# A change to a kernel

A Trainium2 kernel in raw Bass. Each change is traced through the code before it is run; then its result is given, and at the end why.

## The inputs

The reference program's inputs, by name, type and shape:

~~~text
x: float32 [32, 64, 256]
ctx_2048: float32 [32, 64, 256]
mask_1xSxS2_ff0: float32 [1, 64, 64]
L0_attn_Wq: float32 [256, 256]
L0_attn_Wk: float32 [256, 128]
L0_attn_Wv: float32 [256, 128]
L0_attn_Wo: float32 [256, 256]
L0_attn_lam_q1: float32 [8]
L0_attn_lam_k1: float32 [8]
L0_attn_lam_q2: float32 [8]
L0_attn_lam_k2: float32 [8]
L0_attn_g: float32 [16]
L0_xattn_W: float32 [64, 64]
L0_ffn_select_weight: float32 [8, 256, 8]
L0_ffn_select_mean_diff: float32 [8, 256]
L0_ffn_imp_center: float32 [8]
L0_ffn_imp_slope: float32 [8]
L0_ffn_lora_update: float32 [8, 256, 8]
L0_ffn_lora_degen: float32 [8, 256, 8]
L0_ffn_bias_w: float32 [8, 256]
L0_ffn_debias_w: float32 [8, 256]
L1_attn_A_log: float32 [32]
L1_attn_D: float32 [32]
L1_attn_B_w: float32 [64, 256]
L1_attn_B_b: float32 [64]
L1_attn_C_w: float32 [64, 256]
L1_attn_C_b: float32 [64]
L1_attn_dt_w: float32 [32, 256]
L1_attn_dt_b: float32 [32]
L1_attn_out_w: float32 [256, 256]
L1_attn_out_b: float32 [256]
L1_xattn_Wq: float32 [256, 2048]
L1_xattn_bq: float32 [2048]
L1_xattn_Wk: float32 [256, 512]
L1_xattn_bk: float32 [512]
L1_xattn_Wv: float32 [256, 512]
L1_xattn_bv: float32 [512]
L1_xattn_Wo: float32 [2048, 256]
L1_xattn_qn_w: float32 [128]
L1_xattn_kn_w: float32 [128]
L1_ffn_Wg: float32 [8, 256, 256]
L1_ffn_Wu: float32 [8, 256, 256]
L1_ffn_Wd: float32 [8, 256, 256]
L1_ffn_Ga: float32 [2, 256, 64]
L1_ffn_Gb: float32 [2, 64, 256]
L1_ffn_Ua: float32 [2, 256, 64]
L1_ffn_Ub: float32 [2, 64, 256]
L1_ffn_Da: float32 [2, 256, 64]
L1_ffn_Db: float32 [2, 64, 256]
L1_ffn_Wr: float32 [256, 8]
L1_ffn_temperature: float32 [1]
~~~

## The kernel

This version passes the check below. Parts that the changes do not touch are left out, as marked.

~~~python
import math
from contextlib import ExitStack
import numpy as np
import concourse.bass as bass
from concourse import mybir
F32 = mybir.dt.float32
F32R = mybir.dt.float32r
BF16 = mybir.dt.bfloat16
ALU = mybir.AluOpType
ACT = mybir.ActivationFunctionType
AX = mybir.AxisListType
P = 128
BATCH, SEQ, E = 32, 64, 256
TILES = BATCH * SEQ // P
PAIRS = TILES // 2
KC = E // P
# ... lines 17 to 20 left out
class Core:
    def __init__(self, nc, ctx, dram):
        self.nc, self.ctx, self.dram = nc, ctx, dram
        self.psum = ctx.enter_context(nc.psum_tensor("psum", [P, 8, 512], F32))
        self.x = self.sb("x", [P, TILES, E])
        self.row_stats = self.sb("row_stats", [P, TILES, 6])
        self.ident = self.sb("ident", [P, P])
        self.semaphores = []
    def sb(self, name, shape, dtype=F32):
        return self.ctx.enter_context(self.nc.sbuf_tensor(name, shape, dtype))
    def sem(self, name):
        self.semaphores.append(self.nc.alloc_semaphore(name=name))
        return self.semaphores[-1]
# ... lines 34 to 44 left out
        sb = lambda name, shape: scope.enter_context(nc.sbuf_tensor(f"{stage}_{name}", shape, F32))
        self.core = core
# ... lines 47 to 72 left out
    def normalise(self, out, t):
        return self.core.nc.vector.tensor_scalar(
            out, self.core.x[:, t, :], self.mean[:, bass.ts(t, 1)], self.rstd[:, bass.ts(t, 1)],
            ALU.subtract, ALU.mult)
# ... lines 77 to 82 left out
    stats_done = core.sem("first_stats_done")
# ... lines 84 to 107 left out
D_DV = 2 * D_HD
LAMBDA_INIT = 0.8 - 0.6 * math.exp(-0.3 * 12)
RMS_EPS = 1e-6
def differential_attention(core):
    nc, dram, ps, ident = core.nc, core.dram, core.psum, core.ident
    with ExitStack() as scope:
        sb = lambda name, shape, dt=F32: scope.enter_context(nc.sbuf_tensor(f"da_{name}", shape, dt))
        sem = lambda name: core.sem(f"da_{name}")
        ln = RowNorm(core, "da", scope)
# ... lines 117 to 127 left out
        xn, xT = sb("xn", [P, E]), sb("xT", [P, E])
# ... lines 129 to 141 left out
        loaded = sem("loaded")
        consts_set, lam_ready, lam_dots, lam_exps, wo_scaled, lam_steps = (
            sem(n) for n in ("consts_set", "lam_ready", "lam_dots", "lam_exps", "wo_scaled", "lam_steps"))
        xn_ready, xT_psum, xT_ready, projected, v_kept, rot_parts, rot_ready, values_ready, keys_ready = (
            sem(n) for n in ("xn_ready", "xT_psum", "xT_ready", "projected", "v_kept", "rot_parts", "rot_ready", "values_ready", "keys_ready"))
        scored, top_raw, top_ready, shifted, exp_done, probsT_psum, probsT_ready = (
            core.sems("da_" + n, 2) for n in ("scored", "top_raw", "top_ready", "shifted", "exp_done", "probsT_psum", "probsT_ready"))
        heads_psum, headsT_ready, heads_rows, inv_ready, inv_lam, parts_ready, attn_ready, squares_ready, square_sums = (
            sem(n) for n in ("heads_psum", "headsT_ready", "heads_rows", "inv_ready", "inv_lam", "parts_ready", "attn_ready", "squares_ready", "square_sums"))
        rms_logs, rms_ready, scaled_ready, attnT_psum, attnT_ready, out_psum, x_ready, stats_done = (
            sem(n) for n in ("rms_logs", "rms_ready", "scaled_ready", "attnT_psum", "attnT_ready", "out_psum", "x_ready", "stats_done"))
        LOADS = 9 * 16
        block = scope.enter_context(nc.Block())
        def pipeline(eng, turn):
            first, last = 1, TILES - 3
            for t in range(-3, first):
                turn(t, lambda k: 0 <= k < TILES)
            with eng.Fori(first, last) as t:
                turn(t, lambda k: True)
            for t in range(last, TILES + 1):
                turn(t, lambda k: 0 <= k < TILES)
        def started(t, first):
            return not isinstance(t, int) or t >= first
# ... lines 165 to 180 left out
            def turn(t, valid):
                if valid(t):
                    pool.wait_ge(v_kept, t + 1)
                    if started(t, 1):
                        pool.wait_ge(heads_psum, 2 * t)
                    if started(t, -1) and valid(t + 1):
                        pool.wait_ge(keys_ready, t + 2)
                    for half in range(2):
                        rows = slice(64 * half, 64 * half + 64)
                        done = nc.gpsimd.tensor_copy(values[rows, :, :, half * 17:half * 17 + D_DV],
                                                     kept[rows, t].rearrange("p b (h d) -> p b h d", d=D_DV))
                    done.then_inc(values_ready, 1)
                if valid(t + 2):
                    pool.wait_ge(rot_ready, t + 3)
                    if valid(t):
                        pool.wait_ge(values_ready, t + 1)
                    nc.gpsimd.tensor_tensor(
                        keys[:], rot[:, None, 2 * P:3 * P].to_broadcast([P, D_HEADS, P]),
                        head_mask[:, :, None].to_broadcast([P, D_HEADS, P]), ALU.mult).then_inc(keys_ready, 1)
# ... lines 200 to 247 left out
        def _(dve):
# ... lines 249 to 263 left out
            by_head = lambda a: a.rearrange("p (h d) -> p h d", d=D_DV)
            scores = [ps[:, 2 + 2 * r:4 + 2 * r, :].rearrange("p b (h s) -> p (b h) s", s=SEQ) for r in range(2)]
            heads = ps[:, 6:8, :].rearrange("p r (g c) -> p r g c", c=64)
            sums = [heads[:, r, :, 0:34].rearrange("p g (h d) -> p g h d", d=17)[:, :, :, D_DV] for r in range(2)]
# ... lines 268 to 424 left out
PARTS = 3
# ... lines 426 to 428 left out
RING = 3
V_COLS = 32
SELU_SCALE, SELU_ALPHA = 1.0507009873554805, 1.6732632423543772
def feature_attention(core):
    nc, dram, ps, ident = core.nc, core.dram, core.psum, core.ident
    with ExitStack() as scope:
        sb = lambda name, shape, dt=F32: scope.enter_context(nc.sbuf_tensor(f"fa_{name}", shape, dt))
        sem = lambda name: core.sem(f"fa_{name}")
        ln = RowNorm(core, "fa", scope)
        ident_bf = sb("ident_bf", [P, P], BF16)
        w_out = sb("w_out", [P, P])
        rows = sb("rows", [P, E])
# ... lines 441 to 458 left out
        loaded, padded, consts_set, cleared_values, scaled_rstd = (sem(n) for n in ("loaded", "padded", "consts_set", "cleared_values", "scaled_rstd"))
# ... lines 460 to 465 left out
        scored, exp_done, mixed_done, mixedT_ready, mixed_rows, inv_ready, mixed_ready = (
            sem(n) for n in ("scored", "exp_done", "mixed_done", "mixedT_ready", "mixed_rows", "inv_ready", "mixed_ready"))
        mixed_turned, mixed_c_ready, projected, channels_read = (sem(n) for n in ("mixed_turned", "mixed_c_ready", "projected", "channels_read"))
        exp_below_ready, selu_parts, selu_ready, selu_sum, x_ready, stats_done = (
            sem(n) for n in ("exp_below_ready", "selu_parts", "selu_ready", "selu_sum", "x_ready", "stats_done"))
        LOADS, STORES = 2 * PARTS * 16, 2 * PARTS * 16
        block = scope.enter_context(nc.Block())
        def pipeline(eng, turn):
            first, last = 1, TILES - RING
            exists = lambda k: 0 <= k < TILES
            for t in range(-RING, first):
                turn(t, lambda d: (t + d) % RING, lambda d: (t + d) // RING, exists)
            with eng.Fori(0, (last - first) // RING) as i:
                for r in range(RING):
                    turn(RING * i + (first + r), lambda d: (first + r + d) % RING, lambda d: i + (first + r + d) // RING, lambda k: True)
            for t in range(last, TILES + 1):
                turn(t, lambda d: (t + d) % RING, lambda d: (t + d) // RING, exists)
        assert (TILES - RING - 1) % RING == 0
        def started(t, first):
            return not isinstance(t, int) or t >= first
# ... lines 486 to 512 left out
            def turn(t, ring, rounds, valid):
                if valid(t + 3):
                    if started(t, 0):
                        sp.wait_ge(values_psum, t + 1)
                    load_context(t + 3, ring(3))
                if valid(t):
                    max_to_stack(t, ring(0), 1)
                if valid(t + 2):
                    load(t, ring(2), rounds(2))
                if valid(t + 3):
                    store(t, ring(3))
                if valid(t + 1):
                    max_to_stack(t + 1, ring(1), 0)
# ... lines 526 to 548 left out
            def turn(t, ring, rounds, valid):
                if valid(t + 3) and started(t, -2):
                    dve.wait_ge(split_done, t + 3)
                    ln.normalise(rows[:], t + 3).then_inc(rows_ready, 1)
                for b in range(2):
                    for g in range(4):
                        if valid(t + 1):
                            maximum(t + 1, b, 2 * g)
                            maximum(t + 1, b, 2 * g + 1)
                        if g == 1 and b == 0 and valid(t - 1):
                            divide(t - 1, 1)
                        if g == 1 and b == 1 and valid(t):
                            divide(t, 0)
                if valid(t - 1):
                    dve.wait_ge(x_ready, t)
                    nc.vector.bn_stats(core.row_stats[:, t - 1, :], core.x[:, t - 1, :]).then_inc(stats_done, 1)
# ... lines 565 to 668 left out
            def turn(t, ring, rounds, valid):
                if valid(t + 3):
                    split(t + 3, ring(3))
                if valid(t + 1):
                    split_max(t + 1, 0)
                if valid(t - 1):
                    pool.wait_ge(selu_ready, t)
                    nc.gpsimd.tensor_tensor(selu[:], above[:], negative[:], ALU.add).then_inc(selu_sum, 1)
                    pool.wait_ge(selu_sum, t)
                    nc.gpsimd.tensor_tensor(core.x[:, t - 1, :], core.x[:, t - 1, :], selu[:], ALU.add).then_inc(x_ready, 1)
                if valid(t + 1):
                    split_max(t + 1, 1)
# ... lines 681 to 785 left out
F_N, F_S, F_H = 8, 8, 8
# ... lines 787 to 790 left out
WIDE = 4
EXP_LIMIT = 87.0
def selected_update(core):
    nc, dram, ps, ident = core.nc, core.dram, core.psum, core.ident
    with ExitStack() as scope:
        sb = lambda name, shape, dt=F32: scope.enter_context(nc.sbuf_tensor(f"ff_{name}", shape, dt))
        sem = lambda name: core.sem(f"ff_{name}")
        ln = RowNorm(core, "ff", scope)
# ... lines 799 to 801 left out
        center, slope, first = sb("center", [P, F_N]), sb("slope", [P, F_N]), sb("first", [P, F_N])
        ones = sb("ones", [P, P])
        shift_parts, shift = sb("shift_parts", [P, KC, F_IN]), sb("shift", [P, F_IN])
        xn, xT = sb("xn", [P, WIDE, E]), sb("xT", [P, WIDE, E])
# ... lines 806 to 812 left out
        loaded, zeroed, shift_step, shift_psum, shift_ready = (sem(n) for n in ("loaded", "zeroed", "shift_step", "shift_psum", "shift_ready"))
        xn_ready, xT_psum, xT_ready, projected, proj_ready = (sem(n) for n in ("xn_ready", "xT_psum", "xT_ready", "projected", "proj_ready"))
        squares_ready, gate_step, z_ready, gate_exp, hot_ready = (sem(n) for n in ("squares_ready", "gate_step", "z_ready", "gate_exp", "hot_ready"))
        chosen_ready, bias_ready, turned, chosenT_ready, moved_ready, back, x_ready, stats_done = (
            sem(n) for n in ("chosen_ready", "bias_ready", "turned", "chosenT_ready", "moved_ready", "back", "x_ready", "stats_done"))
        LOADS = 6 * 16
# ... lines 819 to 856 left out
        def _(dve):
            ln.on_vector(dve)
            nc.vector.memset(ones[:], 1.0).then_inc(shift_step, 1)
            dve.wait_ge(loaded, LOADS)
            for c in range(KC):
                mean = w_in[:, c, F_MEAN:F_MEAN + F_N]
                nc.vector.tensor_tensor(by_update(shift_parts[:, c, 0:F_SEL], F_S), by_update(w_in[:, c, 0:F_SEL], F_S),
                                        mean[:, :, None].to_broadcast([P, F_N, F_S]), ALU.mult).then_inc(shift_step, 1)
                nc.vector.scalar_tensor_tensor(shift_parts[:, c, F_MEAN:F_MEAN + F_N], mean, 0.5, mean, ALU.mult, ALU.mult).then_inc(shift_step, 1)
                nc.vector.tensor_tensor(by_update(shift_parts[:, c, F_UPD_AT:], F_H), by_update(w_in[:, c, F_UPD_AT:], F_H),
                                        debias[:, c, :, None].to_broadcast([P, F_N, F_H]), ALU.mult).then_inc(shift_step, 1)
            dve.wait_ge(ln.ready, 1)
            dve.wait_ge(shift_ready, 1)
            with dve.Fori(0, TILES // WIDE) as i:
                for u in range(WIDE):
                    ln.normalise(xn[:, u], WIDE * i + u).then_inc(xn_ready, 1)
                for u in range(WIDE):
                    t = WIDE * i + u
                    dve.wait_ge(projected, t + 1)
                    nc.vector.tensor_tensor(proj[:, t, :], ps[:, WIDE + u, 0:F_IN], shift[:], ALU.subtract).then_inc(proj_ready, 1)
            across = lambda a: a[:, :, None].to_broadcast([P, TILES, F_N])
            every = lambda a: a[:, None, :].to_broadcast([P, TILES, F_N])
            nc.vector.tensor_tensor(length[:], ln.rstd[:], ln.rstd[:], ALU.mult).then_inc(gate_step, 1)
            dve.wait_ge(gate_step, 1)
            nc.vector.scalar_tensor_tensor(length[:], length[:], float(E), ln.var[:], ALU.mult, ALU.mult).then_inc(gate_step, 1)
# ... lines 882 to 906 left out
            nc.vector.tensor_tensor(gate[:], gate[:], every(first), ALU.mult).then_inc(gate_step, 1)
            nc.vector.tensor_tensor(keep[:], keep[:], ln.rstd[:], ALU.mult).then_inc(gate_step, 1)
            dve.wait_ge(gate_step, 15)
            nc.vector.tensor_reduce(pick[:], gate[:], AX.X, ALU.max).then_inc(gate_step, 1)
            nc.vector.tensor_tensor(move[:], ln.mean[:], keep[:], ALU.mult).then_inc(gate_step, 1)
# ... lines 912 to 918 left out
            with dve.Fori(0, TILES // WIDE) as i:
                for u in range(WIDE):
                    t = WIDE * i + u
                    nc.vector.tensor_tensor(by_update(chosen[:, u, 0:F_UPD], F_H), by_update(proj[:, t, F_UPD_AT:], F_H),
                                            hot[:, t, :, None].to_broadcast([P, F_N, F_H]), ALU.mult).then_inc(chosen_ready, 1)
# ... lines 924 to 927 left out
                for u in range(WIDE):
# ... lines 929 to 931 left out
                    nc.vector.tensor_tensor(core.x[:, t, :], moved[:, u], ps[:, WIDE + u, 0:E], ALU.add).then_inc(x_ready, 1)
                for u in range(WIDE):
                    t = WIDE * i + u
                    dve.wait_ge(x_ready, t + 1)
                    nc.vector.bn_stats(core.row_stats[:, t, :], core.x[:, t, :]).then_inc(stats_done, 1)
            dve.wait_ge(stats_done, TILES)
        @block.tensor
        def _(pe):
            pe.wait_ge(loaded, LOADS)
# ... lines 941 to 945 left out
            with pe.Fori(0, TILES // WIDE) as i:
                for u in range(WIDE):
                    pe.wait_ge(xn_ready, WIDE * i + u + 1)
                    for c in range(KC):
                        done = nc.tensor.transpose(ps[:, u, c * P:(c + 1) * P], xn[:, u, c * P:(c + 1) * P], ident[:])
                    done.then_inc(xT_psum, 1)
                for u in range(WIDE):
                    pe.wait_ge(xT_ready, WIDE * i + u + 1)
                    for c in range(KC):
                        done = nc.tensor.matmul(ps[:, WIDE + u, 0:F_IN], xT[:, u, c * P:(c + 1) * P], w_in[:, c],
                                                start=(c == 0), stop=(c == KC - 1))
                    done.then_inc(projected, 1)
            with pe.Fori(0, TILES // WIDE) as i:
                for u in range(WIDE):
                    pe.wait_ge(chosen_ready, WIDE * i + u + 1)
                    pe.wait_ge(bias_ready, WIDE * i + u + 1)
                    nc.tensor.transpose(ps[0:F_ROWS, u, 0:P], chosen[:, u], ident[:]).then_inc(turned, 1)
                for u in range(WIDE):
                    pe.wait_ge(chosenT_ready, WIDE * i + u + 1)
                    nc.tensor.matmul(ps[:, WIDE + u, 0:E], chosenT[0:F_ROWS, u], w_back[0:F_ROWS], start=True, stop=True).then_inc(back, 1)
S_HEADS, S_STATE = 32, 64
S_HD = E // S_HEADS
LEVELS = SEQ.bit_length() - 1
def state_space(core):
    nc, dram, ps, ident = core.nc, core.dram, core.psum, core.ident
    with ExitStack() as scope:
        sb = lambda name, shape, dt=F32: scope.enter_context(nc.sbuf_tensor(f"ss_{name}", shape, dt))
        sem = lambda name: core.sem(f"ss_{name}")
        ln = RowNorm(core, "ss", scope)
        w_bc = sb("w_bc", [P, KC, 2 * S_STATE])
        w_dt, w_out = sb("w_dt", [P, KC, S_HEADS]), sb("w_out", [P, KC, E])
        bias_bc = sb("bias_bc", [S_STATE, 2])
# ... lines 978 to 1005 stand in the diff
            for out, src in ((w_bc[:], chunked(dram["ss_w_bc"])), (w_dt[:], chunked(dram["ss_w_dt"])), (w_out[:], chunked(dram["ss_w_out"])),
                             (bias_bc[:], dram["ss_bias_bc"]), (bias_dt[:], dram["ss_bias_dt"]), (skip[:], dram["ss_skip"]),
                             (rate[:], dram["ss_A_log"]), (bias_out[:], dram["ss_bias_out"]), (spans[:], dram["ss_spans"]),
                             (pairs[:], dram["ss_pairs"])):
                sp.dma_start(out, src).then_inc(loaded, 16)
# ... lines 1011 to 1050 stand in the diff
            nc.scalar.activation(dt_tail[:], dt_tail[:], ACT.Ln, bias=1.0).then_inc(tail_log, 1)
# ... lines 1052 to 1072 stand in the diff
            dve.wait_ge(tail_log, 1)
            nc.vector.scalar_tensor_tensor(dt[:], dt[:], 0.0, dt_tail[:], ALU.max, ALU.add).then_inc(soft_step, 1)
            dve.wait_ge(soft_step, 2)
            dve.wait_ge(rate_ready, 1)
            nc.vector.scalar_tensor_tensor(dA[:], dt[:], -1.0, every(rate), ALU.mult, ALU.mult).then_inc(dA_ready, 1)
            dve.wait_ge(scores_ready, TILES)
            nc.vector.tensor_tensor(same[:], scoresT[:], ident[:, None, :].to_broadcast([P, TILES, P]), ALU.mult).then_inc(own_step, 1)
            dve.wait_ge(own_step, 1)
            nc.vector.tensor_reduce(same_dot[:], same[:], AX.X, ALU.add).then_inc(own_step, 1)
            dve.wait_ge(own_step, 2)
# ... lines 1083 to 1160 stand in the diff
G_CHUNK = Q_COLS // G_KV
def three_passes(nc, out, lhsT, rhs, start, stop):
    for k, (i, j) in enumerate(((0, 0), (1, 0), (0, 1))):
        done = nc.tensor.matmul(out, lhsT[i], rhs[j], start=start and k == 0, stop=stop and k == 2)
    return done
def grouped_attention(core):
    nc, dram, ps, ident = core.nc, core.dram, core.psum, core.ident
    with ExitStack() as scope:
        sb = lambda name, shape, dt=F32: scope.enter_context(nc.sbuf_tensor(f"ga_{name}", shape, dt))
        sem = lambda name: core.sem(f"ga_{name}")
        ln = RowNorm(core, "ga", scope)
        raw = sb("raw", [P, KC * Q_COLS])
        w_q_high, w_q_low = sb("w_q_high", [P, KC, Q_COLS], F32R), sb("w_q_low", [P, KC, Q_COLS], F32R)
        w_o_high, w_o_low = sb("w_o_high", [P, G_HEADS, E], F32R), sb("w_o_low", [P, G_HEADS, E], F32R)
        w_k, w_v = sb("w_k", [P, KC, KV_COLS]), sb("w_v", [P, KC, KV_COLS])
        bias_q, bias_v, bias_k = sb("bias_q", [P, Q_COLS]), sb("bias_v", [P, KV_COLS]), sb("bias_k", [P, G_KV])
        gain_q, gain_k, gain = sb("gain_q", [P, 1]), sb("gain_k", [P, 1]), sb("gain", [P, 1])
        mask = sb("mask", [P, SEQ])
        ones, rms_eps = sb("ones", [P, P]), sb("rms_eps", [P, 1])
        xn, ctxT_k, ctxT_v = sb("xn", [P, E]), sb("ctxT_k", [P, KC, P]), sb("ctxT_v", [P, KC, P])
        xT_high, xT_low = sb("xT_high", [P, E], F32R), sb("xT_low", [P, E], F32R)
        q, squares, q_scaled = sb("q", [P, Q_COLS]), sb("squares", [P, Q_COLS]), sb("q_scaled", [P, Q_COLS])
# ... lines 1183 to 1186 left out
        scoresT = sb("scoresT", [P, G_HEADS * SEQ])
# ... lines 1188 to 1191 left out
        loaded, w_q_loaded, w_o_loaded, consts_set, zeroed = (sem(n) for n in ("loaded", "w_q_loaded", "w_o_loaded", "consts_set", "zeroed"))
        w_q_highs, w_q_split, w_o_highs, w_o_split = (sem(n) for n in ("w_q_highs", "w_q_split", "w_o_highs", "w_o_split"))
        ctx_k_ready, ctx_v_ready, xn_ready, xT_psum, xT_highs, xT_ready = (
            sem(n) for n in ("ctx_k_ready", "ctx_v_ready", "xn_ready", "xT_psum", "xT_highs", "xT_ready"))
# ... lines 1196 to 1199 left out
        scored, scoresT_ready, turned, masked, top_ready, shifted, exp_done, totals, inv_ready, probs_ready = (
            sem(n) for n in ("scored", "scoresT_ready", "turned", "masked", "top_ready", "shifted", "exp_done", "totals", "inv_ready", "probs_ready"))
        probsT_psum, probsT_ready, mixed_psum, mixed_highs, mixed_lows, out_psum, x_ready, stats_done = (
            sem(n) for n in ("probsT_psum", "probsT_ready", "mixed_psum", "mixed_highs", "mixed_lows", "out_psum", "x_ready", "stats_done"))
        LOADS = 9 * 16
        HALF = G_HEADS // 2
        block = scope.enter_context(nc.Block())
        def pipeline(eng, turn):
            first, last = 1, TILES - 2
            for t in range(-2, first):
                turn(t, lambda k: 0 <= k < TILES)
            with eng.Fori(first, last) as t:
                turn(t, lambda k: True)
            for t in range(last, TILES + 1):
                turn(t, lambda k: 0 <= k < TILES)
        def started(t, first):
            return not isinstance(t, int) or t >= first
        @block.sync
        def _(sp):
            ctx_rows = chunked(dram["ctxT"])
            for g in range(G_KV):
                columns = slice(g * G_CHUNK, (g + 1) * G_CHUNK)
                sp.dma_start(raw[:].rearrange("p (c q) -> p c q", c=KC)[:, :, columns], chunked(dram["ga_w_q"])[:, :, columns]).then_inc(w_q_loaded, 16)
            for out, src in ((bias_q[:], dram["ga_bias_q"].to_broadcast([P, Q_COLS])),
                             (w_k[:], chunked(dram["ga_w_k"])), (w_v[:], chunked(dram["ga_w_v"])),
                             (bias_v[:], dram["ga_bias_v"].to_broadcast([P, KV_COLS])), (bias_k[:], dram["ga_bias_k"]),
                             (gain_q[:], dram["ga_gain_q"]), (gain_k[:], dram["ga_gain_k"]),
                             (mask[0:SEQ], dram["mask"]), (mask[SEQ:P], dram["mask"])):
                sp.dma_start(out, src).then_inc(loaded, 16)
            def turn(t, valid):
                if valid(t + 1):
                    if started(t, 0):
                        sp.wait_ge(k_psum, t + 1)
                    sp.dma_start(ctxT_k[:], ctx_rows[:, :, bass.ts(t + 1, P)]).then_inc(ctx_k_ready, 16)
                if valid(t):
                    if started(t, 1):
                        sp.wait_ge(v_psum, t)
                    sp.dma_start(ctxT_v[:], ctx_rows[:, :, bass.ts(t, P)]).then_inc(ctx_v_ready, 16)
                if isinstance(t, int) and t == -1:
                    sp.wait_ge(w_q_split, KC)
                    sp.dma_start(raw[:].rearrange("p (h e) -> p h e", e=E), chunked(dram["ga_w_o"])).then_inc(w_o_loaded, 16)
            pipeline(sp, turn)
            sp.wait_ge(ctx_v_ready, 16 * TILES)
            sp.wait_ge(loaded, LOADS)
        @block.gpsimd
        def _(pool):
            nc.gpsimd.memset(values[:], 0.0).then_inc(zeroed, 1)
            pool.wait_ge(zeroed, 1)
            def turn(t, valid):
                if valid(t + 1):
                    pool.wait_ge(k_ready, t + 2)
                    nc.gpsimd.tensor_tensor(k_squares[:], k_raw[:], k_raw[:], ALU.mult).then_inc(k_squared, 1)
                if valid(t + 1):
                    for half in range(2):
                        heads = slice(HALF * half, HALF * (half + 1))
                        columns = slice(HALF * G_HD * half, HALF * G_HD * (half + 1))
                        pool.wait_ge(q_invs, 2 * t + (half + 3))
                        nc.gpsimd.tensor_tensor(q_scaled[:, columns].rearrange("p (h d) -> p h d", d=G_HD), q[:, columns].rearrange("p (h d) -> p h d", d=G_HD),
                                                q_inv[:, heads, None].to_broadcast([P, HALF, G_HD]), ALU.mult).then_inc(q_scaled_ready, 1)
                if isinstance(t, int) and t == -1:
                    pool.wait_ge(w_o_highs, 1)
                    nc.gpsimd.tensor_tensor(w_o_low[:], raw[:].rearrange("p (h e) -> p h e", e=E), w_o_high[:].bitcast(F32), ALU.subtract).then_inc(w_o_split, 1)
            pipeline(pool, turn)
        @block.scalar
        def _(act):
            act.preload_act_table_set(EXP_LN)
            ln.on_scalar(act)
            act.wait_ge(loaded, LOADS)
# ... lines 1268 to 1271 left out
            def query_rms(n, half):
                heads = slice(HALF * half, HALF * (half + 1))
                act.wait_ge(q_sums, 2 * n + (half + 1))
                nc.scalar.activation(q_log[:, heads], q_sum[:, heads], ACT.Ln, bias=rms_eps[:], scale=1.0 / G_HD).then_inc(q_logs, 1)
# ... lines 1276 to 1329 left out
        def _(dve):
# ... lines 1331 to 1347 left out
            def biased(n, g):
# ... lines 1349 to 1351 left out
            def query_sums(n, half):
                columns = slice(HALF * G_HD * half, HALF * G_HD * (half + 1))
# ... lines 1354 to 1418 left out
        def _(pe):
# ... lines 1420 to 1422 left out
            def query(n, g):
                if g >= 2:
                    pe.wait_ge(q_ready, 4 * n + (g - 1))
                for c in range(KC):
                    rows, columns = slice(c * P, (c + 1) * P), slice(g * G_CHUNK, (g + 1) * G_CHUNK)
# ... lines 1428 to 1535 left out
M_EXPERTS, M_FF = 8, 256
M_RANK, M_LORA = 64, 2
FT = M_FF // P
ZONE_CENTER, ZONE_LOW, ZONE_HIGH = 1.0 / math.e, 0.5 - math.log(4.0 / 3.0), 0.5
ZONE_WIDTH, FALLBACK_WIDTH, TINY = 0.1, 0.3, 1e-8
QUAD = 4
def mixture(core):
    nc, dram, ps, ident = core.nc, core.dram, core.psum, core.ident
    with ExitStack() as scope:
        sb = lambda name, shape, dt=F32: scope.enter_context(nc.sbuf_tensor(f"mo_{name}", shape, dt))
        sem = lambda name: core.sem(f"mo_{name}")
        ln = RowNorm(core, "mo", scope)
# ... lines 1548 to 1552 left out
        temperature, first = sb("temperature", [P, 1]), sb("first", [P, M_EXPERTS])
        xn, xT = sb("xn", [P, QUAD, E]), sb("xT", [P, QUAD, E])
# ... lines 1555 to 1563 left out
        loaded, folded_psum, folded, xn_ready, xT_psum, xT_ready, xT_highs, xT_lows, routed, logits_ready, route_step, inverted = (
            sem(n) for n in ("loaded", "folded_psum", "folded", "xn_ready", "xT_psum", "xT_ready", "xT_highs", "xT_lows", "routed",
                             "logits_ready", "route_step", "inverted"))
# ... lines 1567 to 1571 left out
        LOADS = 5 * 16
# ... lines 1573 to 1581 left out
        def _(sp):
# ... lines 1583 to 1593 left out
            rows = dram["out"].rearrange("(t p) e -> p t e", p=P)
# ... lines 1595 to 1641 left out
            def turn(i, later):
                for e in range(M_EXPERTS):
                    for f in range(FT):
                        j = FT * e + f
                        act.wait_ge(wide_psum, MIDS * i + (j + 1))
                        nc.scalar.activation(silu[:, j % 4], ps[:, j % 4, 0:2 * P], ACT.Silu).then_inc(silu_ready, 1)
                        if later(j - 1):
                            middle_high(i, j - 1)
                    if isinstance(i, int) and e + RAW < M_EXPERTS:
                        split_high(e + RAW)
# ... lines 1652 to 1654 left out
        def _(dve):
# ... lines 1656 to 1753 left out
            def middle_low(i, j):
                place = (slice(None), j // FT % 4, j % FT)
# ... lines 1756 to 1766 left out
            def turn(i, later):
                for e in range(M_EXPERTS):
                    if later(e - LAG - 1):
                        add(i, e - LAG - 1, later)
                    for f in range(FT):
                        j = FT * e + f
                        middle(i, j)
                        if later(j - 1):
                            middle_low(i, j - 1)
# ... lines 1776 to 1780 left out
        def _(pe):
# ... lines 1782 to 1807 left out
            def widen(i, e, later):
                if isinstance(i, int):
                    pe.wait_ge(w_lows, MATRICES * e + UP + 1)
                for f in range(FT):
# ... lines 1812 to 1814 left out
                    for k in (GATE, UP):
                        for c in range(KC):
                            columns, rows = slice(f * P, (f + 1) * P), bass.ts(i, 2 * P)
# ... lines 1818 to 1833 left out
            def turn(i, later):
                for e in range(M_EXPERTS):
                    widen(i, e, later)
                    if later(e - LAG):
                        narrow(i, e - LAG, later)
                if isinstance(i, int):
                    pe.wait_ge(w_lows, MATRICES * M_EXPERTS)
# ... lines 1841 to 1844 left out
def decoder(nc, dram, stages=None):
    with ExitStack() as ctx:
        for name in ("q_parts", "k_parts"):
            dram[name] = nc.dram_tensor(name, (STACK, BATCH * C_HEADS, E), BF16, kind="Internal").ap()
        core = Core(nc, ctx, dram)
# ... lines 1850 to 1855 left out
        if stages is not None and 6 not in stages:
# ... lines 1857 to 1864 left out
def swapped(w):
    rows = w.shape[0]
    return w.reshape(rows, -1, 2, D_HD // 2)[:, :, ::-1].reshape(rows, -1)
def layout(inputs):
# ... lines 1869 to 1873 left out
    rows = np.arange(P)
# ... lines 1875 to 1889 left out
    w_out = np.zeros((2, SEQ, 2, SEQ), f32)
# ... lines 1891 to 1908 left out
    spans, pairs = [], []
# ... lines 1910 to 1930 left out
def kernel(**inputs):
# ... lines 1932 to 1935 left out
    dram = {n: nc.dram_tensor(f"in_{n}", v.shape, mybir.dt.from_np(v.dtype), kind="ExternalInput").ap() for n, v in arrays.items()}
    dram["out"] = nc.dram_tensor("out", (BATCH * SEQ, E), F32, kind="ExternalOutput").ap()
# ... lines 1938 to 1940 left out
~~~

## The check

Each version is built for the chip and then run in the instruction-level simulator with its race detector on. The run must end, and the outputs must be finite and agree with the reference within bounds. A version can fail by a data race, a semaphore race, a deadlock, NaN or inf, wrong values, a read of memory that it has not written, or a refusal by the build. The simulator fills memory that was never written with NaN and refuses most reads of bytes that still belong to an earlier tile.

## Change 1, to the kernel above

~~~diff
--- before.py
+++ after.py
@@ -978,28 +978,41 @@
         bias_dt, skip, rate, bias_out = sb("bias_dt", [P, S_HEADS]), sb("skip", [P, S_HEADS]), sb("rate", [P, S_HEADS]), sb("bias_out", [P, E])
         spans = sb("spans", [P, LEVELS, P])
         pairs = sb("pairs", [P, LEVELS, P])
-        xn, xT = sb("xn", [P, 2, E]), sb("xT", [P, 2, E])
-        bcT = sb("bcT", [S_STATE, 2, 2, P])
+        xn, xn_kept = sb("xn", [P, 2, E]), sb("xn_kept", [P, TILES, E])
+        xT, bcT = sb("xT", [P, 2, E]), sb("bcT", [S_STATE, 2, 2, P])
         dt, dt_tail, dA = (sb(name, [P, TILES, S_HEADS]) for name in ("dt", "dt_tail", "dA"))
         scoresT = sb("scoresT", [P, TILES, P])
         same, same_dot = sb("same", [P, TILES, P]), sb("same_dot", [P, TILES])
         own = sb("own", [P, TILES, S_HEADS])
-        decay = sb("decay", [P, TILES, LEVELS, S_HEADS])
-        level_scores = sb("level_scores", [P, 2, LEVELS, P])
-        xdt, inputs = sb("xdt", [P, 2, E]), sb("inputs", [P, 2, LEVELS, E])
-        own_rows, outputs = sb("own_rows", [P, 2, E]), sb("outputs", [P, 2, LEVELS, E])
+        decay, decay_dt = (sb(name, [P, TILES, LEVELS, S_HEADS]) for name in ("decay", "decay_dt"))
+        level_scores, inputs = sb("level_scores", [P, 2, LEVELS, P]), sb("inputs", [P, 2, LEVELS, E])
+        outputs, own_rows = sb("outputs", [P, LEVELS, E]), sb("own_rows", [P, 2, E])
+        sums = sb("sums", [P, 2, LEVELS // 2, E])
         yT = sb("yT", [P, 2, E])
         loaded = sem("loaded")
-        xn_ready, xT_psum, xT_ready, projected, bc_ready, dt_raw, scored, scores_ready = (
-            sem(n) for n in ("xn_ready", "xT_psum", "xT_ready", "projected", "bc_ready", "dt_raw", "scored", "scores_ready"))
-        soft_step, tail_exp, tail_log, rate_ready, dA_ready, spans_psum, decay_ready, own_step = (
-            sem(n) for n in ("soft_step", "tail_exp", "tail_log", "rate_ready", "dA_ready", "spans_psum", "decay_ready", "own_step"))
-        pool_step, inputs_ready, own_ready, biased, level_ready, level_psum, outputs_ready, y_psum, yT_ready, out_psum, x_ready, stats_done = (
-            sem(n) for n in ("pool_step", "inputs_ready", "own_ready", "biased", "level_ready", "level_psum", "outputs_ready",
+        xn_ready, xn_kept_ready, xT_psum, xT_ready, projected, bc_ready, dt_raw, scored, scores_ready = (
+            sem(n) for n in ("xn_ready", "xn_kept_ready", "xT_psum", "xT_ready", "projected", "bc_ready", "dt_raw", "scored", "scores_ready"))
+        soft_step, tail_exp, tail_log, rate_ready, dA_ready, spans_psum, decay_ready, decay_dt_ready, own_step = (
+            sem(n) for n in ("soft_step", "tail_exp", "tail_log", "rate_ready", "dA_ready", "spans_psum", "decay_ready", "decay_dt_ready", "own_step"))
+        inputs_ready, own_ready, biased, level_ready, level_psum, outputs_ready, sums_ready, y_psum, yT_ready, out_psum, x_ready, stats_done = (
+            sem(n) for n in ("inputs_ready", "own_ready", "biased", "level_ready", "level_psum", "outputs_ready", "sums_ready",
                              "y_psum", "yT_ready", "out_psum", "x_ready", "stats_done"))
         LOADS = 10 * 16
         by_head = lambda a: a.rearrange("p (h d) -> p h d", d=S_HD)
         per_head = lambda a: a[:, :, None].to_broadcast([P, S_HEADS, S_HD])
+        def pipeline(eng, turn, before):
+            first = 3
+            rounds = (TILES - before - first) // 2
+            exists = lambda k: 0 <= k < TILES
+            for t in range(-before, first):
+                turn(t, lambda d: (t + d) % 2, exists)
+            with eng.Fori(0, rounds) as i:
+                for r in range(2):
+                    turn(2 * i + (first + r), lambda d: (first + r + d) % 2, lambda k: True)
+            for t in range(first + 2 * rounds, TILES + 1):
+                turn(t, lambda d: (t + d) % 2, exists)
+        def started(t, first):
+            return not isinstance(t, int) or t >= first
         block = scope.enter_context(nc.Block())
         @block.sync
         def _(sp):
@@ -1011,40 +1024,45 @@
             sp.wait_ge(loaded, LOADS)
         @block.gpsimd
         def _(pool):
+            pool.wait_ge(loaded, LOADS)
+            with pool.Fori(0, TILES) as t:
+                pool.wait_ge(xn_kept_ready, t + 1)
+                nc.gpsimd.tensor_tensor(core.x[:, t, :], core.x[:, t, :], bias_out[:], ALU.add).then_inc(biased, 1)
             pool.wait_ge(own_step, 4)
-            pool.wait_ge(decay_ready, LEVELS)
-            with pool.Fori(0, PAIRS) as i:
-                for u in range(2):
-                    t = 2 * i + u
-                    pool.wait_ge(xn_ready, t + (TILES + 1))
-                    nc.gpsimd.tensor_tensor(by_head(xdt[:, u]), by_head(xn[:, u]), per_head(dt[:, t, :]), ALU.mult).then_inc(pool_step, 1)
-                    pool.wait_ge(pool_step, t + 1)
-                    nc.gpsimd.tensor_tensor(inputs[:, u].rearrange("p m (h d) -> p m h d", d=S_HD),
-                                            by_head(xdt[:, u])[:, None].to_broadcast([P, LEVELS, S_HEADS, S_HD]),
-                                            decay[:, t, :, :, None].to_broadcast([P, LEVELS, S_HEADS, S_HD]), ALU.mult).then_inc(inputs_ready, 1)
-                for u in range(2):
-                    t = 2 * i + u
-                    nc.gpsimd.tensor_tensor(by_head(own_rows[:, u]), by_head(xn[:, u]), per_head(own[:, t, :]), ALU.mult).then_inc(own_ready, 1)
-                    nc.gpsimd.tensor_tensor(core.x[:, t, :], core.x[:, t, :], bias_out[:], ALU.add).then_inc(biased, 1)
+            pool.wait_ge(decay_dt_ready, LEVELS)
+            def turn(t, place, valid):
+                if valid(t + 2):
+                    if started(t, 0):
+                        pool.wait_ge(level_psum, t + 1)
+                    nc.gpsimd.tensor_tensor(inputs[:, place(2)].rearrange("p m (h d) -> p m h d", d=S_HD),
+                                            by_head(xn_kept[:, t + 2, :])[:, None].to_broadcast([P, LEVELS, S_HEADS, S_HD]),
+                                            decay_dt[:, t + 2, :, :, None].to_broadcast([P, LEVELS, S_HEADS, S_HD]), ALU.mult).then_inc(inputs_ready, 1)
+                if valid(t + 1):
+                    if started(t, 1):
+                        pool.wait_ge(y_psum, t)
+                    nc.gpsimd.tensor_tensor(by_head(own_rows[:, place(1)]), by_head(xn_kept[:, t + 1, :]), per_head(own[:, t + 1, :]),
+                                            ALU.mult).then_inc(own_ready, 1)
+            pipeline(pool, turn, 2)
         @block.scalar
         def _(act):
             act.preload_act_table_set(EXP_LN)
             ln.on_scalar(act)
             act.wait_ge(loaded, LOADS)
             nc.scalar.activation(rate[:], rate[:], ACT.Exp).then_inc(rate_ready, 1)
-            with act.Fori(0, PAIRS) as i:
-                ns = [act.snap(2 * i + (u + 1)) for u in range(2)]
-                for u, n in enumerate(ns):
-                    act.wait_ge(xT_psum, n)
-                    nc.scalar.copy(xT[:, u], ps[:, u, 0:E]).then_inc(xT_ready, 1)
-                for u, n in enumerate(ns):
-                    act.wait_ge(projected, n)
+            def project(t, place, valid):
+                if valid(t + 1):
+                    act.wait_ge(xT_psum, t + 2)
+                    nc.scalar.copy(xT[:, place(1)], ps[:, place(1), 0:E]).then_inc(xT_ready, 1)
+                if valid(t):
+                    act.wait_ge(projected, t + 1)
                     for k in range(2):
-                        done = nc.scalar.activation(bcT[:, u, k], ps[0:S_STATE, 2 + u, k * P:(k + 1) * P], ACT.Identity, bias=bias_bc[:, k:k + 1])
+                        done = nc.scalar.activation(bcT[:, place(0), k], ps[0:S_STATE, 2 + place(0), k * P:(k + 1) * P],
+                                                    ACT.Identity, bias=bias_bc[:, k:k + 1])
                     done.then_inc(bc_ready, 1)
-                for u, n in enumerate(ns):
-                    act.wait_ge(scored, n)
-                    nc.scalar.copy(scoresT[:, 2 * i + u, :], ps[:, 6 + u, 0:P]).then_inc(scores_ready, 1)
+                if valid(t - 1):
+                    act.wait_ge(scored, t)
+                    nc.scalar.copy(scoresT[:, t - 1, :], ps[:, 6 + place(-1), 0:P]).then_inc(scores_ready, 1)
+            pipeline(act, project, 1)
             act.wait_ge(soft_step, 1)
             nc.scalar.activation(dt_tail[:], dt_tail[:], ACT.Exp, scale=-1.0).then_inc(tail_exp, 1)
             act.wait_ge(tail_exp, 1)
@@ -1052,21 +1070,27 @@
             for m in range(LEVELS):
                 act.wait_ge(spans_psum, m + 1)
                 nc.scalar.activation(decay[:, :, m, :], ps[:, m, :].rearrange("p (t h) -> p t h", h=S_HEADS), ACT.Exp).then_inc(decay_ready, 1)
-            with act.Fori(0, PAIRS) as i:
-                for u in range(2):
-                    act.wait_ge(y_psum, 2 * i + (u + 1))
-                    nc.scalar.copy(yT[:, u], ps[:, 6 + u, 0:E]).then_inc(yT_ready, 1)
+            def turn(t, place, valid):
+                if valid(t):
+                    act.wait_ge(y_psum, t + 1)
+                    nc.scalar.copy(yT[:, place(0)], ps[:, 6, 0:E]).then_inc(yT_ready, 1)
+            pipeline(act, turn, 2)
         @block.vector
         def _(dve):
             ln.on_vector(dve)
             dve.wait_ge(ln.ready, 1)
-            dve.wait_ge(loaded, LOADS)
-            with dve.Fori(0, PAIRS) as i:
-                for u in range(2):
-                    ln.normalise(xn[:, u], 2 * i + u).then_inc(xn_ready, 1)
-                for u in range(2):
-                    dve.wait_ge(projected, 2 * i + (u + 1))
-                    nc.vector.tensor_tensor(dt[:, 2 * i + u, :], ps[:, 4 + u, 0:S_HEADS], bias_dt[:], ALU.add).then_inc(dt_raw, 1)
+            def project(t, place, valid):
+                if valid(t + 2):
+                    if started(t, 0):
+                        dve.wait_ge(xT_psum, t + 1)
+                    ln.normalise(xn[:, place(2)], t + 2).then_inc(xn_ready, 1)
+                    ln.normalise(xn_kept[:, t + 2, :], t + 2).then_inc(xn_kept_ready, 1)
+                if isinstance(t, int) and t == 0:
+                    dve.wait_ge(loaded, LOADS)
+                if valid(t):
+                    dve.wait_ge(projected, t + 1)
+                    nc.vector.tensor_tensor(dt[:, t, :], ps[:, 4 + place(0), 0:S_HEADS], bias_dt[:], ALU.add).then_inc(dt_raw, 1)
+            pipeline(dve, project, 2)
             every = lambda a: a[:, None, :].to_broadcast([P, TILES, S_HEADS])
             dve.wait_ge(dt_raw, TILES)
             nc.vector.scalar_tensor_tensor(dt_tail[:], dt[:], -1.0, dt[:], ALU.mult, ALU.max).then_inc(soft_step, 1)
@@ -1083,78 +1107,91 @@
             nc.vector.tensor_tensor(own[:], dt[:], same_dot[:, :, None].to_broadcast([P, TILES, S_HEADS]), ALU.mult).then_inc(own_step, 1)
             dve.wait_ge(own_step, 3)
             nc.vector.tensor_tensor(own[:], own[:], every(skip), ALU.add).then_inc(own_step, 1)
-            dve.wait_ge(decay_ready, LEVELS)
-            with dve.Fori(0, PAIRS) as i:
-                for u in range(2):
-                    ln.normalise(xn[:, u], 2 * i + u).then_inc(xn_ready, 1)
-                for u in range(2):
-                    nc.vector.tensor_tensor(level_scores[:, u], pairs[:], scoresT[:, 2 * i + u, None, :].to_broadcast([P, LEVELS, P]),
+            for m in range(LEVELS):
+                dve.wait_ge(decay_ready, m + 1)
+                nc.vector.tensor_tensor(decay_dt[:, :, m, :], decay[:, :, m, :], dt[:], ALU.mult).then_inc(decay_dt_ready, 1)
+            def turn(t, place, valid):
+                if valid(t):
+                    if started(t, 1):
+                        dve.wait_ge(sums_ready, t)
+                    dve.wait_ge(level_psum, t + 1)
+                    nc.vector.tensor_tensor(outputs[:].rearrange("p m (h d) -> p m h d", d=S_HD),
+                                            ps[:, 3 * place(0):3 * place(0) + 3, :].rearrange("p k (m h d) -> p (k m) h d", m=2, d=S_HD),
+                                            decay[:, t, :, :, None].to_broadcast([P, LEVELS, S_HEADS, S_HD]), ALU.mult).then_inc(outputs_ready, 1)
+                    dve.wait_ge(outputs_ready, t + 1)
+                    nc.vector.tensor_tensor(sums[:, place(0)], outputs[:, 0:LEVELS // 2], outputs[:, LEVELS // 2:], ALU.add).then_inc(sums_ready, 1)
+                if valid(t + 2):
+                    nc.vector.tensor_tensor(level_scores[:, place(2)], pairs[:], scoresT[:, t + 2, None, :].to_broadcast([P, LEVELS, P]),
                                             ALU.mult).then_inc(level_ready, 1)
-                for u in range(2):
-                    t = 2 * i + u
-                    dve.wait_ge(level_psum, t + 1)
-                    nc.vector.tensor_tensor(outputs[:, u].rearrange("p m (h d) -> p m h d", d=S_HD),
-                                            ps[:, 3 * u:3 * u + 3, :].rearrange("p k (m h d) -> p (k m) h d", m=2, d=S_HD),
-                                            decay[:, t, :, :, None].to_broadcast([P, LEVELS, S_HEADS, S_HD]), ALU.mult).then_inc(outputs_ready, 1)
-                for u in range(2):
-                    t = 2 * i + u
-                    dve.wait_ge(out_psum, t + 1)
-                    dve.wait_ge(biased, t + 1)
-                    nc.vector.tensor_tensor(core.x[:, t, :], core.x[:, t, :], ps[:, 6 + u, E:2 * E], ALU.add).then_inc(x_ready, 1)
-                    dve.wait_ge(x_ready, t + 1)
-                    nc.vector.bn_stats(core.row_stats[:, t, :], core.x[:, t, :]).then_inc(stats_done, 1)
+                if valid(t - 1):
+                    dve.wait_ge(out_psum, t)
+                    dve.wait_ge(biased, TILES)
+                    nc.vector.tensor_tensor(core.x[:, t - 1, :], core.x[:, t - 1, :], ps[:, 7, 0:E],
+                                            ALU.add).then_inc(x_ready, 1)
+                    dve.wait_ge(x_ready, t)
+                    nc.vector.bn_stats(core.row_stats[:, t - 1, :], core.x[:, t - 1, :]).then_inc(stats_done, 1)
+            pipeline(dve, turn, 2)
             dve.wait_ge(stats_done, TILES)
         @block.tensor
         def _(pe):
-            pe.wait_ge(loaded, LOADS)
-            with pe.Fori(0, PAIRS) as i:
-                ns = [pe.snap(2 * i + (u + 1)) for u in range(2)]
-                for u, n in enumerate(ns):
-                    pe.wait_ge(xn_ready, n)
+            def project(t, place, valid):
+                if valid(t + 1):
+                    pe.wait_ge(xn_ready, t + 2)
                     for c in range(KC):
-                        done = nc.tensor.transpose(ps[:, u, c * P:(c + 1) * P], xn[:, u, c * P:(c + 1) * P], ident[:])
+                        done = nc.tensor.transpose(ps[:, place(1), c * P:(c + 1) * P], xn[:, place(1), c * P:(c + 1) * P], ident[:])
                     done.then_inc(xT_psum, 1)
-                for u, n in enumerate(ns):
-                    pe.wait_ge(xT_ready, n)
-                    rows = lambda c: xT[:, u, c * P:(c + 1) * P]
+                if isinstance(t, int) and t == -1:
+                    pe.wait_ge(loaded, LOADS)
+                if valid(t):
+                    pe.wait_ge(xT_ready, t + 1)
+                    if started(t, 2):
+                        pe.wait_ge(dt_raw, t - 1)
+                    rows = lambda c: xT[:, place(0), c * P:(c + 1) * P]
                     for k in range(2):
                         for c in range(KC):
-                            nc.tensor.matmul(ps[0:S_STATE, 2 + u, k * P:(k + 1) * P], w_bc[:, c, k * S_STATE:(k + 1) * S_STATE], rows(c),
+                            nc.tensor.matmul(ps[0:S_STATE, 2 + place(0), k * P:(k + 1) * P], w_bc[:, c, k * S_STATE:(k + 1) * S_STATE], rows(c),
                                              start=(c == 0), stop=(c == KC - 1))
                     for c in range(KC):
-                        done = nc.tensor.matmul(ps[:, 4 + u, 0:S_HEADS], rows(c), w_dt[:, c], start=(c == 0), stop=(c == KC - 1))
+                        done = nc.tensor.matmul(ps[:, 4 + place(0), 0:S_HEADS], rows(c), w_dt[:, c], start=(c == 0), stop=(c == KC - 1))
                     done.then_inc(projected, 1)
-                for u, n in enumerate(ns):
-                    pe.wait_ge(bc_ready, n)
-                    nc.tensor.matmul(ps[:, 6 + u, 0:P], bcT[:, u, 0], bcT[:, u, 1], start=True, stop=True).then_inc(scored, 1)
+                if valid(t - 1):
+                    pe.wait_ge(bc_ready, t)
+                    if started(t, 3):
+                        pe.wait_ge(scores_ready, t - 2)
+                    nc.tensor.matmul(ps[:, 6 + place(-1), 0:P], bcT[:, place(-1), 0], bcT[:, place(-1), 1], start=True, stop=True).then_inc(scored, 1)
+            pipeline(pe, project, 1)
             pe.wait_ge(dA_ready, 1)
-            pe.wait_ge(bc_ready, TILES)
             for m in range(LEVELS):
                 nc.tensor.matmul(ps[:, m, :], spans[:, m], dA[:].rearrange("p t h -> p (t h)"), start=True, stop=True).then_inc(spans_psum, 1)
-            with pe.Fori(0, PAIRS) as i:
-                ns = [pe.snap(2 * i + (u + 1)) for u in range(2)]
-                for u, n in enumerate(ns):
-                    pe.wait_ge(level_ready, n)
-                    pe.wait_ge(inputs_ready, n)
+            def turn(t, place, valid):
+                if valid(t + 1):
+                    pe.wait_ge(level_ready, t + 2)
+                    pe.wait_ge(inputs_ready, t + 2)
+                    if started(t, 1):
+                        pe.wait_ge(outputs_ready, t)
                     for m in range(LEVELS):
-                        done = nc.tensor.matmul(ps[:, 3 * u + m // 2, (m % 2) * E:(m % 2 + 1) * E], level_scores[:, u, m], inputs[:, u, m],
-                                                start=True, stop=True)
+                        done = nc.tensor.matmul(ps[:, 3 * place(1) + m // 2, (m % 2) * E:(m % 2 + 1) * E], level_scores[:, place(1), m],
+                                                inputs[:, place(1), m], start=True, stop=True)
                     done.then_inc(level_psum, 1)
-                for u, n in enumerate(ns):
-                    pe.wait_ge(own_ready, n)
-                    pe.wait_ge(outputs_ready, n)
+                if valid(t - 1):
+                    pe.wait_ge(yT_ready, t)
+                    if started(t, 2):
+                        pe.wait_ge(x_ready, t - 1)
                     for c in range(KC):
-                        y = ps[:, 6 + u, c * P:(c + 1) * P]
-                        nc.tensor.matmul(y, own_rows[:, u, c * P:(c + 1) * P], ident[:], start=True, stop=False)
-                        for m in range(LEVELS):
-                            done = nc.tensor.matmul(y, outputs[:, u, m, c * P:(c + 1) * P], ident[:], start=False, stop=(m == LEVELS - 1))
-                    done.then_inc(y_psum, 1)
-                for u, n in enumerate(ns):
-                    pe.wait_ge(yT_ready, n)
-                    for c in range(KC):
-                        done = nc.tensor.matmul(ps[:, 6 + u, E:2 * E], yT[:, u, c * P:(c + 1) * P], w_out[:, c],
+                        done = nc.tensor.matmul(ps[:, 7, 0:E], yT[:, place(-1), c * P:(c + 1) * P], w_out[:, c],
                                                 start=(c == 0), stop=(c == KC - 1))
                     done.then_inc(out_psum, 1)
+                if valid(t):
+                    pe.wait_ge(own_ready, t + 1)
+                    pe.wait_ge(sums_ready, t + 1)
+                    for c in range(KC):
+                        columns = slice(c * P, (c + 1) * P)
+                        y = ps[:, 6, columns]
+                        nc.tensor.matmul(y, own_rows[:, place(0), columns], ident[:], start=True, stop=False)
+                        for m in range(LEVELS // 2):
+                            done = nc.tensor.matmul(y, sums[:, place(0), m, columns], ident[:], start=False, stop=(m == LEVELS // 2 - 1))
+                    done.then_inc(y_psum, 1)
+            pipeline(pe, turn, 2)
 G_HEADS, G_KV, G_HD = 16, 4, 128
 G_GROUP = G_HEADS // G_KV
 Q_COLS, KV_COLS = G_HEADS * G_HD, G_KV * G_HD
~~~

### Trace

1. The hunks, in order.
 - Buffers: `xn_kept` [P,16,256] and `decay_dt` [P,16,6,32] added; `xdt` removed; `outputs` single-slot; `sums` [P,2,3,256] added. Semaphores: `xn_kept_ready`, `decay_dt_ready`, `sums_ready` added, `pool_step` removed. A local `pipeline` and `started` appear.
 - Pool: the bias add moves early, behind `xn_kept_ready`; `inputs` comes from `xn_kept` and `decay_dt`; `own_rows` is pipelined.
 - ACT: projection copies (banks 0-3, 6, 7) pipelined; `yT` always copied from bank 6.
 - DVE: two normalises per tile; `decay_dt`; then outputs, sums, level scores and the residual add from bank 7.
 - PE: projection and main phase pipelined; levels in banks 0-2 / 3-5, y in bank 6, out in bank 7.

2. Loop bounds. TILES = 16, LEVELS = 6. With `before` = 1, `rounds` = 6: int turns -1..2, dynamic 3..14, then 15, 16. With `before` = 2, `rounds` = 5: -2..2, dynamic 3..12, then 13..16. Inside the loops `t + 2` reaches 14 and `t - 1` is at least 2, so `lambda k: True` is honest. In the loop t = 2i+3+r, so `(first + r + d) % 2` is the parity of t+d. Every tile is visited once by each branch.

3. Space. Growth is 16 KiB + 12 KiB - 2 KiB, with `outputs` plus `sums` unchanged at 12 KiB: 26 KiB. The stage's printed buffers and `core.x` come to roughly 130 KiB, far from the roughly 208 KiB the Trainium skill gives as usable. Two more semaphores net; whether `decoder` returns them between stages is in left-out lines, against 256 in the hardware.

4. Projection, xn. Does DVE overwrite `xn` before the transpose reads it? In turn t it writes tile t+2 to slot t%2 after `dve.wait_ge(xT_psum, t + 1)`, so tile t is already transposed. Turns -2 and -1 write fresh slots. Closed.

5. Projection, banks 0 and 1. PE turn t transposes tile t+1 over tile t-1's bank. In turn t-1 PE waited `xT_ready` t, so tile t-1 has been copied. ACT overwrites `xT` of tile t-1 in turn t after waiting `projected` t in turn t-1. Closed.

6. Projection, banks 2-7. Tile t's bc bank held tile t-2; PE turn t-1 waited `bc_ready` t-1. The dt bank has `pe.wait_ge(dt_raw, t - 1)`. The score bank for tile t-1 held tile t-3, covered by `scores_ready` t-2. `bcT` of tile t overwrites tile t-2; ACT turn t-1 waited `scored` t-1. All close.

7. Do the projection waits form a cycle? For middle turn 6:
 - DVE normalises tile 8 after tile 6's transpose (PE turn 5).
 - PE transposes tile 7, which DVE normalised in turn 5.
 - `xT_ready` 7 comes from ACT turn 5, `dt_raw` 5 from DVE turn 4, `bc_ready` 6 from ACT turn 5, `scores_ready` 4 from ACT turn 4.
 - ACT turn 6 needs PE turn 6 items in PE's own order.
 At the start PE reaches `loaded` at t = -1 and DVE at t = 0; both precede the first use of `w_bc`, `w_dt`, `bias_dt`. No cycle.

8. The early bias add. Can Pool alter `core.x` tile t before a normalise reads it? Both reads of tile t precede the increment: the second normalise carries `xn_kept_ready`, and the `xn` one sits ahead of it on DVE, which the Trainium skill calls strict FIFO. No later line normalises from `core.x`; the main phase reads `xn_kept`. The old second normalise therefore lost its reader legitimately. The residual add waits `biased` TILES. `bias_out` is behind Pool's `loaded` wait. Closed.

9. Spans matmuls, where `pe.wait_ge(bc_ready, TILES)` was removed. Banks 0-5 need the projection readers gone: banks 0, 1 by `xT_ready` 16 (turn 15); banks 2, 3 by `bc_ready` 16, waited in turn 16 since `valid(15)` holds; banks 4, 5 by `dA_ready`, after `dt_raw` TILES. Banks 6, 7 are reused only behind `own_ready`, whose Pool side waited `own_step` 4, after DVE's `scores_ready` TILES. Closed.

10. `decay_dt`. DVE waits `decay_ready` m+1 for each m and reads `dt` after `soft_step` 2 was waited. Pool waits `decay_dt_ready` 6 and saw `xn_kept_ready` 16 in its loop. Through `inputs_ready`, PE's first level write into banks 0-2 also follows ACT's six `decay` reads. The value xn·(dt·decay) equals the old (xn·dt)·decay up to rounding.

11. Main phase, first trips.
 - DVE turns -2, -1: level scores 0, 1. Pool turns -2, -1: inputs 0, 1 and own 0.
 - PE turn -1: levels of tile 0, `level_psum` 1. PE turn 0: levels of tile 1, then waits `own_ready` 1 and `sums_ready` 1.
 - DVE turn 0: outputs, sums of tile 0, level scores 2. PE then does y of tile 0; ACT copies it.
 - PE turn 1: levels 2 after `outputs_ready` 1, out of tile 0 after `yT_ready` 1, y of tile 1.
 - DVE turn 1: sums 1, level scores 3, then `out_psum` 1. No hang.

12. Main-phase slots, turn t.
 - `level_scores` and `inputs` tile t+2 replace tile t: both writers have waited `level_psum` t+1.
 - `own_rows` tile t+1 replaces tile t-1: `pool.wait_ge(y_psum, t)`.
 - `outputs`: its only reader is the sums add, `sums_ready` t is waited, and the sums add itself waits `outputs_ready` t+1.
 - Level banks of tile t+1: `outputs_ready` t.

13. `sums[:, place(0)]` has no direct wait on y of tile t-2. Is this a race? DVE turn t-1 waited `out_psum` t-1, and that out matmul (PE turn t-1) was issued after y of tile t-2 (PE turn t-2). The Trainium skill states that MATMULs complete in program order, so the reads are over. For t = 0, 1 the slots are new. Closed.

14. Single banks 6 and 7. y of tile t is written after the same PE turn's `yT_ready` t, so bank 6 is free. Out of tile t-1 waits `x_ready` t-1, so DVE has read tile t-2. `yT` tile t overwrites tile t-2 after `y_psum` t+1, issued behind out of tile t-2. Each `start=True` in bank 6 comes after the other column half has finished, so its bit clearing harms nothing.

15. Middle turn 8 and the tail. PE needs `level_ready` 10 and `inputs_ready` 10 (turn 7), `outputs_ready` 8 (DVE turn 7), `yT_ready` 8 (ACT turn 7), `x_ready` 7 (DVE turn 7), `own_ready` 9 (Pool turn 7) and `sums_ready` 9 (early in DVE turn 8, ahead of its `out_psum` wait). Turn 16: PE does out 15, DVE adds it, `stats_done` reaches 16. No hang.

16. Operands and values. Pool touches only SBUF; each DVE operation has at most one PSUM tensor; shapes match [P,6,32,8]. `sums` m holds outputs m and m+3, so three matmuls plus own cover all six levels.

17. Weighing. No fault was found. The riskiest new access is the `sums` overwrite, closed by `dve.wait_ge(out_psum, t)` one turn earlier together with PE order. What is left is the unseen semaphore total and any builder limit on dynamic operands. A pass is the forecast.

Verdict before the run: it passes the check (chance of passing: 87 in 100).

### Result

The version passed the check.

## Why change 1 passed

A near version failed with a data race:

~~~text
PsumBankConflict: PSUM bank conflict (core 0): PE WRITE(psum) and the earlier DVE READ(psum) both use PSUM bank 7, partitions 0-31, and nothing orders them: the earlier instruction is DVE instruction #919 and engine PE is only synchronized with DVE instructions through #918.
Prior Instruction I-5166 : DVE TensorTensor wait:S[ss_biased]>=16 out=[dt.float32@x_set:[[4096, 128], [1, 256]]] in=[dt.float32@x_set:[[4096, 128], [1, 256]], dt.float32@psum_set+3584:[[4096, 128], [1, 256]]] op=AluOpType.add  update:S[ss_x_ready]++1
[cut]
~~~

From that version to this one:

~~~diff
--- before.py
+++ after.py
@@ -1074,5 +1074,5 @@
                 if valid(t):
                     act.wait_ge(y_psum, t + 1)
-                    nc.scalar.copy(yT[:, place(0)], ps[:, 6, place(0) * E:(place(0) + 1) * E]).then_inc(yT_ready, 1)
+                    nc.scalar.copy(yT[:, place(0)], ps[:, 6, 0:E]).then_inc(yT_ready, 1)
             pipeline(act, turn, 2)
         @block.vector
@@ -1127,5 +1127,5 @@
                     dve.wait_ge(out_psum, t)
                     dve.wait_ge(biased, TILES)
-                    nc.vector.tensor_tensor(core.x[:, t - 1, :], core.x[:, t - 1, :], ps[:, 7, place(-1) * E:(place(-1) + 1) * E],
+                    nc.vector.tensor_tensor(core.x[:, t - 1, :], core.x[:, t - 1, :], ps[:, 7, 0:E],
                                             ALU.add).then_inc(x_ready, 1)
                     dve.wait_ge(x_ready, t)
@@ -1176,8 +1176,8 @@
                 if valid(t - 1):
                     pe.wait_ge(yT_ready, t)
-                    if started(t, 3):
-                        pe.wait_ge(x_ready, t - 2)
+                    if started(t, 2):
+                        pe.wait_ge(x_ready, t - 1)
                     for c in range(KC):
-                        done = nc.tensor.matmul(ps[:, 7, place(-1) * E:(place(-1) + 1) * E], yT[:, place(-1), c * P:(c + 1) * P], w_out[:, c],
+                        done = nc.tensor.matmul(ps[:, 7, 0:E], yT[:, place(-1), c * P:(c + 1) * P], w_out[:, c],
                                                 start=(c == 0), stop=(c == KC - 1))
                     done.then_inc(out_psum, 1)
@@ -1187,5 +1187,5 @@
                     for c in range(KC):
                         columns = slice(c * P, (c + 1) * P)
-                        y = ps[:, 6, place(0) * E + c * P:place(0) * E + (c + 1) * P]
+                        y = ps[:, 6, columns]
                         nc.tensor.matmul(y, own_rows[:, place(0), columns], ident[:], start=True, stop=False)
                         for m in range(LEVELS // 2):
~~~

The easiest place to break is PSUM bank 7. PE writes each tile's output there, and DVE reads it back in the residual add.

In turn t, PE writes tile t-1 to `ps[:, 7, 0:E]`. The guard is `pe.wait_ge(x_ready, t - 1)`, active from `started(t, 2)`. `x_ready` at t-1 covers adds 0 to t-2, so DVE's read of the previous tile is over. For tile 0, at t = 1, no earlier add exists.

The near version put alternate tiles in two column halves, `place(-1) * E`, and waited only for `x_ready, t - 2` from `started(t, 3)`. That covers adds 0 to t-3, so the add of tile t-2 could still be reading the other half of bank 7. The message names this: a DVE TensorTensor reads `psum_set+3584` (7 × 512, the lower half), carries `ss_x_ready`, and PE is synchronized only through #918 while the read is #919. The PE instruction is not printed; it is likely the output matmul.

The deciding rule is the Trainium skill's PSUM page: two engines must be kept apart by bank and quadrant, not by address. The message agrees. Bank 6 was already guarded in both versions by `pe.wait_ge(yT_ready, t)`.

On a chip. No chip run of this version is shown, and a pass in the simulator leaves that open.

The trace in hindsight. The forecast was right. Step 14 decided it: "Out of tile t-1 waits `x_ready` t-1, so DVE has read tile t-2" is the exact wait that the near version lacked. 

Step 17 ranked the `sums` overwrite as riskiest; the near run shows bank 7 was the tighter place. Step 13's order for `sums` still recounts correctly.

The run settles step 3's doubt about semaphores and space for the build, and step 17's about dynamic operands. Step 3 rested on left-out lines for the semaphore total. Recounted, its growth of 16 + 12 - 2 = 26 KiB, its total near 130 KiB and its two net semaphores hold.

To carry over. When a pipelining change lets PE write a PSUM bank while DVE drains an earlier tile, check that PE's wait count covers the last read of that whole bank, even when the two tiles use different column halves.
